# A change to a kernel

A Trainium2 kernel in raw Bass. Each change is traced through the code before it is run; then its result is given, and at the end why.

## The inputs

From the reference program:

~~~python
kernel_name = 'mk_seq_postln_d1_jaxref_r8_b17c87'
_drawn_inputs = setup_inputs
def setup_inputs(seed: int=0):
    np.random.seed(seed)
    _w = jnp.asarray
    def _L0_attn_setup():
        import jax, jax.numpy as jnp
        import numpy as np
        B, N, D = (8, 128, 512)
        H = 8
        HEAD_DIM = D // H
        E = HEAD_DIM // H
        key = jax.random.key(seed)
        ks = jax.random.split(key, 7)
        s = 0.02
        return {'x': jax.random.normal(ks[0], (B, N, D), dtype=jnp.float32), 'Wqk_w': jax.random.normal(ks[1], (2 * HEAD_DIM, D), dtype=jnp.float32) * s, 'Wqk_b': jnp.zeros((2 * HEAD_DIM,), dtype=jnp.float32), 'Wv_w': jax.random.normal(ks[2], (HEAD_DIM, D), dtype=jnp.float32) * s, 'Wv_b': jnp.zeros((HEAD_DIM,), dtype=jnp.float32), 'Wo_w': jax.random.normal(ks[3], (D, HEAD_DIM), dtype=jnp.float32) * s, 'Wo_b': jnp.zeros((D,), dtype=jnp.float32)}
    _L0_attn_in = _L0_attn_setup()
    def _L0_ffn_setup():
        import jax, jax.numpy as jnp
        import numpy as np
        H = 512
        I = 1792
        G = 128
        def dequant(q, s, g=G):
            O, In = q.shape
            return (q.reshape(O, In // g, g).astype(s.dtype) * s[:, :, None]).reshape(O, In)
        key = jax.random.key(seed)
        ks = jax.random.split(key, 7)
        x = jax.random.normal(ks[0], (2, 256, H), dtype=jnp.float32)
        def mk_qlinear(kq, ksc, out_d, in_d):
            q = jax.random.randint(kq, (out_d, in_d), -8, 8, dtype=jnp.int32)
            s = jax.random.uniform(ksc, (out_d, in_d // G), dtype=jnp.float32, minval=0.005, maxval=0.02)
            return (q, s)
        gate_q, gate_s = mk_qlinear(ks[1], ks[2], I, H)
        up_q, up_s = mk_qlinear(ks[3], ks[4], I, H)
        down_q, down_s = mk_qlinear(ks[5], ks[6], H, I)
        return {'x': x, 'gate_q': gate_q, 'gate_s': gate_s, 'up_q': up_q, 'up_s': up_s, 'down_q': down_q, 'down_s': down_s}
    _L0_ffn_in = _L0_ffn_setup()
    _d = {'L0_attn_x': _L0_attn_in['x'], 'L0_attn_Wqk_w': _L0_attn_in['Wqk_w'], 'L0_attn_Wqk_b': _L0_attn_in['Wqk_b'], 'L0_attn_Wv_w': _L0_attn_in['Wv_w'], 'L0_attn_Wv_b': _L0_attn_in['Wv_b'], 'L0_attn_Wo_w': _L0_attn_in['Wo_w'], 'L0_attn_Wo_b': _L0_attn_in['Wo_b'], 'L0_ffn_gate_q': _L0_ffn_in['gate_q'], 'L0_ffn_gate_s': _L0_ffn_in['gate_s'], 'L0_ffn_up_q': _L0_ffn_in['up_q'], 'L0_ffn_up_s': _L0_ffn_in['up_s'], 'L0_ffn_down_q': _L0_ffn_in['down_q'], 'L0_ffn_down_s': _L0_ffn_in['down_s']}
    _x0 = _d['L0_attn_x']
    _d['L0_attn_x'] = jax.random.normal(jax.random.fold_in(jax.random.key(seed), 1), (2, 1024, 512), dtype=_x0.dtype)
    del _x0
    return _d
def setup_inputs(seed=0):
    import zlib
    import numpy as np
    out = dict(_drawn_inputs(seed))
    spreads = {'L0_attn_Wqk_b': (0.0, 0.8), 'L0_attn_Wv_b': (0.0, 0.8), 'L0_attn_Wo_b': (0.0, 0.1)}
    factors = {'L0_attn_Wqk_w': 8.0, 'L0_attn_Wv_w': 8.0, 'L0_attn_Wo_w': 8.0}
    for name, (base, spread) in spreads.items():
        noise = np.random.default_rng([zlib.crc32(name.encode()), seed]).standard_normal(out[name].shape)
        drawn = base * np.exp(spread * noise) if base else spread * noise
        out[name] = jnp.asarray(drawn.astype(out[name].dtype))
    for name, factor in factors.items():
        out[name] = (out[name] * factor).astype(out[name].dtype)
    return out
~~~

## The kernel

This version passes the check below. Parts that the changes do not touch are left out, as marked.

~~~python
from contextlib import ExitStack
import numpy as np
import concourse.bass as bass
from concourse import mybir
ALU = mybir.AluOpType
ACT = mybir.ActivationFunctionType
F32 = mybir.dt.float32
F16 = mybir.dt.float16
I32 = mybir.dt.int32
AX = mybir.AxisListType
P = 128
B, N, D = 2, 1024, 512
T = B * N
H, E = 8, 8
HD = H * E
I = 1792
C = D // P
G = I // P
TB = 512
# ... lines 20 to 26 stand in the diff
PARTS = 4 * (1 + N // TB)
VC = 32
HG = 4
NG = H // HG
STEPS = NG * KT
# ... lines 32 to 38 stand in the diff
HELD = 4
# ... lines 40 to 46 stand in the diff
            return ctx.enter_context(nc.sbuf_tensor(name, shape, dt))
        def sem(name):
            return ctx.enter_context(nc.semaphore(name))
        stack = [sb(f"stack{b}", [P, 2 * TH * N], F16) for b in range(B)]
        qs = [stack[b][:, 0:TH * N].rearrange("p (k t n) -> p k t n", k=N // TB, t=TH) for b in range(B)]
        ks = [stack[b][:, TH * N:].rearrange("p (t n) -> p t n", t=TH) for b in range(B)]
# ... lines 53 to 61 left out
        gamma = sb("gamma", [P, B], F32)
        arena = sb("arena", [P, NB, C * TB], F32)
        xt = [arena[:, k, :].rearrange("p (c n) -> p c n", c=C) for k in range(2)]
        vst = [arena[:, 2 + b, :].rearrange("p (k h v) -> p k h v", k=KT, h=H) for b in range(B)]
        x1t = [arena[:, k, :].bitcast(F16).rearrange("p (t m n) -> p t m n", t=BT, n=P) for k in range(NB)]
        x1v = [arena[:, k, :].bitcast(F16).rearrange("p (t s c n) -> p s c t n", t=BT, s=2, c=C) for k in range(NB)]
        x1 = sb("x1", [P, T // P, D], F32)
# ... lines 69 to 72 left out
        wu = sb("wu", [P, C, I], F16)
        pbuf = sb("pbuf", [P, 4, 2 * TB], F32)
        sg = [pbuf[:, 0, k * TB:(k + 1) * TB] for k in range(2)]
        wob = sb("wob", [P, BT, D], F32)
# ... lines 77 to 83 stand in the diff
        gs_s, us_s = [scales[:, k * G * C:(k + 1) * G * C].rearrange("p (g c) -> p g c", g=G) for k in range(2)]
        ds_s = scales[:, 2 * G * C:].rearrange("p (c g) -> p c g", c=C)
# ... lines 86 to 89 left out
        ident = sb("ident", [P, P], F32)
        mhalf = sb("mhalf", [P, BT], F32)
# ... lines 92 to 99 stand in the diff
        mres = sb("mres", [P, HG * BT], F32)
        mp = sb("mp", [P, 2, 3 * HG * BT], F16)
        mrows = sb("mrows", [3 * HG * BT, 2, P], F16)
        ident16 = sb("ident16", [P, P], F16)
# ... lines 104 to 107 left out
        ps = ctx.enter_context(nc.psum_tensor("ps", [P, 8, TB], F32))
        bank = [ps[:, k, :] for k in range(8)]
        AVB = 6
        VTB = (3, AVB)
        gbank, ubank = (bank[4], bank[7]), (bank[5], bank[6])
        RING = (4, 5, 7)
        s_xt = [[sem(f"xt_loaded{k}_{c}") for c in range(C)] for k in range(2)]
        s_wqk = sem("qk_weights_loaded")
# ... lines 116 to 121 stand in the diff
        s_dq = sem("down_q_loaded")
        s_id = sem("identity_ready")
        s_fill = sem("stack1_filled")
        s_pick = sem("pick_columns_ready")
        s_zero = sem("v_zeroed")
# ... lines 127 to 140 left out
        s_low = sem("qk_low_ready")
        s_put = sem("rows_placed_in_psum")
# ... lines 143 to 149 stand in the diff
        s_mld = [sem(f"max_rows_in_stack{g}") for g in range(NG)]
        s_scf = sem("scores_full")
        s_exp = sem("exp_done")
        s_av = sem("av_step_done")
        s_ave = sem("av_evacuated")
        s_rec = sem("denominators_inverted")
        s_add = sem("attention_added")
# ... lines 157 to 174 left out
        s_tf = sem("results_turned")
        s_tr = sem("results_added")
# ... lines 177 to 221 stand in the diff
            return slice(part, part + 3, 2) if kind == 0 else slice(2 * part, 2 * part + 2)
        def place_rows(engine, jj):
            for kind in range(2):
                for part in range(2):
                    for slot in range(4)[half_slots(kind, part)]:
                        r, at = ROWS * jj + E * slot, kind * HD + jj * HD // 2
                        src = (high, low)[part][at:at + HD // 2, :]
                        if kind:
                            engine.dma_start(ks[1][r:r + E, :, :], src).then_inc(s_stk1[jj], 16)
# ... lines 231 to 234 left out
        def first_unit(n):
            u, r = divmod(n, H * BT * 2)
            g, r = divmod(r, FG)
            tt, r = divmod(r, BT * 4)
            qt, r = divmod(r, 4)
            half, jj = divmod(r, 2)
# ... lines 241 to 249 stand in the diff
                    blk = t // G - 1
                    turns[blk] = p
                    slots[p] = [[], [("turn", blk, 0)], [("turn", blk, 1)], [("turn", blk, 2), ("turn", blk, 3)]]
                elif t < TILES and t + LAG <= p:
# ... lines 254 to 258 left out
        slots, turns = slots_of_periods()
# ... lines 260 to 265 left out
        def _(sp):
            def load_xt(b):
                for k in range(2):
                    if b == 0 and k == 0:
                        sp.dma_start(wqk_s[:], wqkT).then_inc(s_wqk, 16)
                    for c in range(C):
                        q0 = (2 * b + k) * TB
                        sp.dma_start(xt[k][:, c, :], xT[c, :, q0:q0 + TB]).then_inc(s_xt[k][c], 16)
                    if b == 0 and k == 0:
                        sp.dma_start(bqk_s[:], bqk).then_inc(s_bqk, 16)
            load_xt(0)
            sp.dma_start(wv_s[:], wvT).then_inc(s_wv, 16)
            sp.dma_start(bv_s[:], bv).then_inc(s_wv, 16)
# ... lines 279 to 288 stand in the diff
                    sp.dma_start(qs[b][r:r + 3, k, 2 * g:2 * g + 2, :],
                                 mrows[6 * BT * jj:6 * BT * (jj + 1), f % 2, :]).then_inc(s_mld[g], 16)
            max_rows(0)
            sp.dma_start(gs_s[:], gs).then_inc(s_sc, 16)
            sp.dma_start(us_s[:], us).then_inc(s_sc, 16)
            sp.dma_start(ds_s[:], ds).then_inc(s_sc, 16)
            sp.dma_start(x1[:, 0:8, :], x[0:8].rearrange("t p n -> p t n")).then_inc(s_x[0], 16)
            sp.wait_ge(s_low, 3)
            sp.wait_ge(s_fill, 6)
            place_rows(sp, 1)
            max_rows(1)
            max_rows(2)
            max_rows(3)
            for jj in range(2):
                sp.wait_ge(s_stk1[jj], 16 * PARTS)
            sp.wait_ge(s_vt, B)
            sp.dma_start(x1[:, 8:16, :], x[8:16].rearrange("t p n -> p t n")).then_inc(s_x[1], 16)
            def turn_x1(u):
# ... lines 307 to 313 stand in the diff
                max_rows(f)
                if f == 5:
                    turn_x1(0)
            for u in range(1, NB):
                turn_x1(u)
            for blk in range(NB - 1):
                sp.wait_ge(s_res, BT * (blk + 1))
                sp.dma_start(out[blk * BT:(blk + 1) * BT].rearrange("t p n -> p t n"),
                             x1[:, blk * BT:(blk + 1) * BT, :]).then_inc(s_out, 16)
            for t in range(T // P - BT, T // P):
                sp.wait_ge(s_res, t + 1)
                sp.dma_start(out[t], x1[:, t, :]).then_inc(s_out, 16)
            sp.wait_ge(s_out, 16 * (NB - 1 + BT))
        @block.gpsimd
        def _(pool):
# ... lines 329 to 389 left out
            def x1_parts(u, t):
# ... lines 391 to 394 left out
                nc.gpsimd.tensor_copy(split[:, t, 0, :], x1[:, n, :]).then_inc(s_hi, 1)
# ... lines 396 to 398 left out
            def apply(n, done, tiles=range(BT)):
                pool.wait_ge(s_rstd, n + 1)
                for t in tiles:
                    x1_t = x1[:, (n % NB) * BT + t, :]
                    nc.gpsimd.tensor_scalar(x1_t, x1_t, mv[:, t, 0:1], rstd[:, t:t + 1], ALU.subtract, ALU.mult)\
# ... lines 404 to 415 stand in the diff
                        add_attention(u, t)
                if f == 4:
# ... lines 418 to 447 left out
        def _(act):
# ... lines 449 to 462 left out
            def high_parts(b):
# ... lines 464 to 466 left out
                for k in range(2):
                    cols = slice(k * TB, (k + 1) * TB)
                    if b:
# ... lines 470 to 472 left out
                        nc.scalar.activation(high[:, cols], qkf[:, cols], ACT.Copy).then_inc(s_high, 1)
# ... lines 474 to 476 left out
            def keep(n):
                kind, k, t = placed[n]
                act.wait_ge(s_put, n + 1)
                if kind:
                    nc.scalar.activation(ks[0][:, t, k * TB:(k + 1) * TB], bank[PUT[n % 3]], ACT.Identity,
# ... lines 482 to 516 stand in the diff
                    wo_out(u, k)
                if kind == "M":
                    max_out(u)
# ... lines 520 to 526 left out
                keep(n)
            project_v(0)
# ... lines 529 to 546 stand in the diff
                  .then_inc(s_gs[t % 2], 1)
            def silu(t):
# ... lines 549 to 553 left out
            def down_out(t, c):
                blk, i = divmod(t, G)
                act.wait_ge(s_df[c], t + 1)
                if i < G - 1:
                    dst, scl = bank[c], dr[:, c, i:i + 1]
                else:
                    dst, scl = y[:, blk % 2, c, :], ds_s[:, c, i:i + 1]
                    if blk >= 2:
                        act.wait_ge(s_tf, BT * (blk - 1))
# ... lines 563 to 570 stand in the diff
                if p < TILES:
                    scale_gate(p, 0)
# ... lines 573 to 583 left out
        def _(pe):
# ... lines 585 to 621 left out
            def put(n):
# ... lines 623 to 629 left out
                for part in range(2):
                    mm = nc.tensor.matmul(bank[PUT[n % 3]], pick[:, kind, part, t, :],
                                          (high, low)[part][:, k * TB:(k + 1) * TB], start=(part == 0), stop=(part == 1))
                mm.then_inc(s_put, 1)
            def first_pass(n):
                u, g, tt, qt, half, jj = first_unit(n)
                b, k = divmod(u, N // TB)
                t = 2 * g + tt
                if b == 0 and qt == 0 and jj == 0:
                    pe.wait_ge(s_kept, 3 * t + 2 + half if k == 0 else 3 * TH + t + 1)
                elif n == 2 * H * BT * 2:
# ... lines 641 to 677 stand in the diff
                b, k = divmod(u, N // TB)
# ... lines 679 to 686 stand in the diff
                    pe.wait_ge(s_projr, 6)
# ... lines 688 to 697 stand in the diff
                pe.wait_ge(s_exp, 2 * n + 2)
# ... lines 699 to 709 stand in the diff
            pe.wait_ge(s_still, 1)
            for _ in range(10):
                nc.tensor.matmul(bank[7], still[:, 0:P], still[:], start=True, stop=True)
# ... lines 713 to 724 left out
            for n, use in enumerate(before):
                ring_use(*use)
# ... lines 727 to 743 stand in the diff
                    pe.wait_ge(s_gs[t % 2], C * (t // 2) + c)
                for a in range(2):
                    mm = nc.tensor.matmul(gbank[t % 2], wg[:, c, i * P:(i + 1) * P], x1v[blk][:, a, c, :, :],
                                          start=(c == 0 and a == 0), stop=(a == 1), skip_group_check=True)
                mm.then_inc(s_gf[t % 2], 1)
            def up(t, c):
                blk, i = divmod(t, G)
# ... lines 751 to 757 stand in the diff
                mm.then_inc(s_uf[t % 2], 1)
            def down(t, c):
                blk, i = divmod(t, G)
                if c == 0:
# ... lines 762 to 768 stand in the diff
                    pe.wait_ge(s_tr, BT * (blk - 1) + c + 1)
                for a in range(2):
# ... lines 771 to 777 stand in the diff
                    mm = nc.tensor.transpose(bank[k][:, c * P:(c + 1) * P], y[:, blk % 2, c, k * P:(k + 1) * P],
                                             ident[:])
# ... lines 780 to 793 stand in the diff
                for k, (group, c) in enumerate(((gate, 0), (up, 0), (gate, 1), (up, 1))):
                    if p < TILES:
# ... lines 796 to 798 left out
                    slot(p, k)
        @block.vector
# ... lines 801 to 810 stand in the diff
                for k in range(2):
                    dve.wait_ge(s_projr, 3 * b + k + 1)
                    nc.vector.tensor_reduce(tops[:, k:k + 1], qkf[:, k * TB:(k + 1) * TB], AX.X, ALU.max,
# ... lines 814 to 816 left out
            def scale_row(b):
                dve.wait_ge(s_turned, b + 1)
                src = bank[3][0:1, 0:P].rearrange("p (a n) -> p a n", a=2)
                nc.vector.tensor_reduce(row[:, 0:2], src, AX.X, ALU.max).then_inc(s_row, 1)
# ... lines 821 to 835 left out
            def low_parts():
                dve.wait_ge(s_unit, 3)
                for k in range(2):
                    cols = slice(k * TB, (k + 1) * TB)
                    dve.wait_ge(s_high, k + 1)
                    nc.vector.scalar_tensor_tensor(out=low[:, cols], in0=qkf[:, cols], scalar=unit[:, 0:1],
                                                   in1=high[:, cols], op0=ALU.mult, op1=ALU.subtract).then_inc(s_low, 1)
            def place_v(b):
                dve.wait_ge(s_vt, b + 1)
                for k in range(2):
                    src = bank[VTB[b]].rearrange("p (t k h e) -> p t k h e", t=BT, k=2, h=H)[:, :, k, :, :]
                    nc.vector.tensor_copy(vst[b][:, k * BT:(k + 1) * BT, :, 0:E], src).then_inc(s_vc, 1)
# ... lines 848 to 871 stand in the diff
            def mean_variance(n):
                dve.wait_ge(s_bn, BT * (n + 1))
                if n > NB:
                    dve.wait_ge(s_res, BT * (n - NB))
# ... lines 876 to 886 left out
            def scale_ratios():
# ... lines 888 to 890 left out
                nc.vector.tensor_scalar(small[:], small[:], TINY * TINY / 4, TINY, ALU.is_lt, ALU.mult).then_inc(s_raw, 1)
                dve.wait_ge(s_raw, 2)
                nc.vector.tensor_tensor(scales[:], small[:], scales[:], ALU.add).then_inc(s_raw, 1)
# ... lines 894 to 896 left out
                for first, last, n in ((0, 2 * G * C, C), (2 * G * C, 3 * G * C, G)):
                    own, after, to = [tile[:, first:last].rearrange("p (a n) -> p a n", n=n)
                                      for tile in (scales, small, ratio)]
                    nc.vector.tensor_tensor(to[:, :, 0:n - 1], own[:, :, 0:n - 1], after[:, :, 1:n], ALU.mult)\
                      .then_inc(s_ratio, 1)
            row_maxima(0)
# ... lines 903 to 917 stand in the diff
                    row_maxima(1)
                if n == 38:
                    scale_row(1)
# ... lines 921 to 928 stand in the diff
                    for k in range(2):
# ... lines 930 to 936 stand in the diff
                if t == 0 and c == 0:
                    dve.wait_ge(s_ratio, 2)
                nc.vector.tensor_scalar(ubank[t % 2], ubank[t % 2], ur[:, t % G, c:c + 1], None, ALU.mult)\
                  .then_inc(s_us[t % 2], 1)
            def product(t):
                dve.wait_ge(s_uf[t % 2], C * (t // 2 + 1))
                dve.wait_ge(s_gs[t % 2], C * (t // 2 + 1))
                nc.vector.scalar_tensor_tensor(out=sg[t % 2], in0=ubank[t % 2], scalar=us_s[:, t % G, C - 1:C],
                                               in1=sg[t % 2], op0=ALU.mult, op1=ALU.mult).then_inc(s_us[t % 2], 1)
            def down_out(t, c):
                blk, i = divmod(t, G)
                dve.wait_ge(s_df[c], t + 1)
                if i < G - 1:
                    dst, scl = bank[c], dr[:, c, i:i + 1]
                else:
                    dst, scl = y[:, blk % 2, c, :], ds_s[:, c, i:i + 1]
                    if blk >= 2:
                        dve.wait_ge(s_tf, BT * (blk - 1))
                nc.vector.tensor_scalar(dst, bank[c], scl, None, ALU.mult).then_inc(s_dr[c], 1)
            def add_result(blk, k):
                n = BT * blk + k
                dve.wait_ge(s_tf, n + 1)
                nc.vector.tensor_tensor(x1[:, n, :], bank[k], x1[:, n, :], ALU.add).then_inc(s_tr, 1)
            def result_stats(blk, k):
                n = BT * blk + k
                dve.wait_ge(s_tr, n + 1)
# ... lines 963 to 970 stand in the diff
                        add_result(*args)
# ... lines 972 to 1005 left out
            for k in range(BT):
                x1_t = x1[:, (NB - 1) * BT + k, :]
                dve.wait_ge(s_rstd, 2 * NB + k)
                nc.vector.tensor_scalar(x1_t, x1_t, mv[:, k, 0:1], rstd[:, k:k + 1], ALU.subtract, ALU.mult)\
                  .then_inc(s_res, 1)
def kernel(L0_attn_x, L0_attn_Wqk_w, L0_attn_Wqk_b, L0_attn_Wv_w, L0_attn_Wv_b, L0_attn_Wo_w, L0_attn_Wo_b,
# ... lines 1012 to 1014 left out
    x = np.asarray(L0_attn_x).reshape(T, D)
    wqk, bqk = np.asarray(L0_attn_Wqk_w), np.asarray(L0_attn_Wqk_b)
# ... lines 1017 to 1025 stand in the diff
        "wqkT": wqk.T.reshape(C, P, 2 * HD).transpose(1, 0, 2),
# ... lines 1027 to 1033 stand in the diff
        "us": np.asarray(L0_ffn_up_s).reshape(G, P, C).transpose(1, 0, 2),
        "dq": np.asarray(L0_ffn_down_q).T.reshape(G, P, D),
        "ds": np.asarray(L0_ffn_down_s).reshape(C, P, G).transpose(1, 0, 2),
# ... lines 1037 to 1039 left out
    args = [nc.dram_tensor(name, a.shape, mybir.dt.from_np(a.dtype), kind="ExternalInput").ap()
# ... lines 1041 to 1045 left out
~~~

## The check

Each version is built for the chip and then run in the instruction-level simulator with its race detector on. The run must end, and the outputs must be finite and agree with the reference within bounds. A version can fail by a data race, a semaphore race, a deadlock, NaN or inf, wrong values, a read of memory that it has not written, or a refusal by the build. The simulator fills memory that was never written with NaN and refuses most reads of bytes that still belong to an earlier tile.

## Change 1, to the kernel above

~~~diff
--- before.py
+++ after.py
@@ -20,7 +20,6 @@
 NB = T // TB
 BT = TB // P
 KT = N // P
-KR = 96
 TH = H // 2
 ROWS = P // 2
 MROW = 4 * E
@@ -32,7 +31,7 @@
 ALL = NB * STEPS
 FG = HG * BT * 2
 FIRST = NB * NG * FG
-AHEAD = FG + 12
+AHEAD = FG + 14
 TILES = NB * G
 LAG = 3
 NM = 6
@@ -40,7 +39,7 @@
 TINY = 2.0 ** -62
 EPS = 1e-5
 MINUS_ONES = float(np.array([0xBC00BC00], np.uint32).view(np.float32)[0])
-def build(nc, x, xT, wqkT, bqk, wvT, bv, woT, gq, gs, uq, us, dq, ds, out):
+def build(nc, x, xT, wqkT, bqk, wvT, bv, woT, bo, gq, gs, uq, us, dq, ds, out):
     ctx = ExitStack()
     with ctx:
         def sb(name, shape, dt):
@@ -77,7 +76,7 @@
         split = sb("split", [P, BT, 2, D], F16)
         wqk_s = sb("wqk_s", [P, C, 2 * HD], F32)
         wv_s = sb("wv_s", [P, C, HD], F32)
-        wo_s = sb("wo_s", [KR, D], F32)
+        wo_s = sb("wo_s", [2 * HD, D], F32)
         bqk_s = sb("bqk_s", [P, 1], F32)
         bv_s = sb("bv_s", [P, 1], F32)
         scales = sb("scales", [P, 3 * G * C], F32)
@@ -92,8 +91,8 @@
         warm = sb("warm", [P, 1], F32)
         still = sb("still", [P, TB], F16)
         avt = sb("avt", [P, 2, TB], F32)
-        att = sb("att", [P, BT, KR], F32)
-        attT = sb("attT", [KR, TB], F32)
+        att = sb("att", [P, BT, HD], F32)
+        attT = sb("attT", [2 * HD, TB // 2], F32)
         rec = sb("rec", [P, BT, HG], F32)
         mxh = sb("mxh", [P, 2, HG * BT, 2], F32)
         mx = sb("mx", [P, 2, HG * BT], F32)
@@ -116,6 +115,8 @@
         s_bqk = sem("qk_bias_loaded")
         s_wv = sem("v_weights_loaded")
         s_wo = sem("out_weights_loaded")
+        s_bo = sem("out_bias_loaded")
+        s_xb = sem("bias_added_to_x")
         s_x = [sem(f"x_loaded{b}") for b in range(B)]
         s_gu = sem("gate_up_loaded")
         s_sc = sem("ffn_scales_loaded")
@@ -143,7 +144,11 @@
         s_kept = sem("rows_kept_in_stack0")
         s_stk1 = [sem(f"rows_in_stack1_half{jj}") for jj in range(2)]
         s_rf = sem("ring_full")
-        s_rr = {"dve": sem("ring_read_by_dve"), "act": sem("ring_read_by_act")}
+        s_rr = sem("first_pass_reduced")
+        s_m0 = sem("first_max_turn_read")
+        s_of = sem("turn_full")
+        s_out = sem("turn_read_by_act")
+        s_norm = sem("attention_normalised")
         s_mxc = sem("maxima_combined")
         s_msp = sem("maxima_split")
         s_mrow = sem("max_parts_ready")
@@ -177,45 +182,59 @@
         s_res = sem("result_ready")
         s_out = sem("output_stored")
         block = ctx.enter_context(nc.Block())
-        def ring_at(n):
-            first = [("first", AHEAD + 4 * n + j, 0) for j in range(4) if AHEAD + 4 * n + j < FIRST]
-            other = []
+        def firsts_at(n, pair):
+            m = AHEAD + 4 * n + 2 * pair
+            return range(m, min(m + 2, FIRST))
+        before = [("first", n) for n in range(AHEAD)]
+        before.insert(FG + 6, ("M", 0))
+        ring_order = before + [("first", n) for n in range(AHEAD, FIRST)]
+        ring_index = {use: i for i, use in enumerate(ring_order)}
+        def ring_bank(*use):
+            return bank[RING[ring_index[use] % 3]]
+        def ring_count(*use):
+            return ring_index[use] + 1
+        def wait_ring_read(engine, kind, n):
+            if kind == "first":
+                engine.wait_ge(s_rr, n + 1)
+            else:
+                engine.wait_ge(s_m0, 1)
+        def turns_at(n, pair):
+            if pair == 0:
+                return []
             f, r = divmod(n + 3, KT)
             if r == 0 and f < NB * NG:
-                other.append(("M", f, 0))
+                return [("M", f, 0)]
             f, r = divmod(n - 9, KT)
-            if r == 0 and 0 <= f:
-                other.append(("avT", f, 0))
+            if r == 0 and f >= 0:
+                return [("avT", f, 0)]
             u, r = divmod(n - STEPS, STEPS)
-            if 0 <= u < NB - 1:
-                if r == 2:
-                    other.append(("attT", u, 0))
-                if r in WO_AT:
-                    other.append(("wo", u, WO_AT.index(r)))
-            return first + other
-        WO_AT = (4, 6, 7, 8)
-        before = [("first", n, 0) for n in range(AHEAD)]
-        before.insert(FG + 4, ("M", 0, 0))
-        tail = [("avT", NB * NG - 1, 0), ("attT", NB - 1, 0)] + [("wo", NB - 1, k) for k in range(BT)]
-        ring_order = before + [use for n in range(ALL) for use in ring_at(n)]
-        BEFORE_TAIL = len(ring_order)
-        ring_order = ring_order + tail
-        ring_index = {use: i for i, use in enumerate(ring_order)}
-        def ring_bank(*use):
-            i = ring_index[use]
-            return bank[RING[i % 3] if i < BEFORE_TAIL else (i - BEFORE_TAIL) % C]
-        def ring_count(*use):
-            return ring_index[use] + 1
-        def reader(use):
-            return "act" if use[0] in ("attT", "wo", "M") else "dve"
-        read_counts = []
-        for i, use in enumerate(ring_order):
-            read_counts.append(1 + sum(reader(other) == reader(use) for other in ring_order[:i]))
-        def wait_read(engine, *use):
-            engine.wait_ge(s_rr[reader(use)], read_counts[ring_index[use]])
-        def wait_ring_read(engine, end):
-            for name in ("dve", "act"):
-                engine.wait_ge(s_rr[name], sum(reader(use) == name for use in ring_order[:end]))
+            if 0 <= u < NB - 1 and r == 2:
+                return [("attT", u, 0)]
+            if 0 <= u < NB - 1 and r in WO_AT:
+                return [("wo", u, WO_AT.index(r))]
+            return []
+        WO_AT = (3, 4)
+        tail = [("avT", NB * NG - 1, 0), ("attT", NB - 1, 0), ("wo", NB - 1, 0), ("wo", NB - 1, 1)]
+        def in_shared_banks():
+            order = []
+            for n in range(ALL):
+                for pair in range(2):
+                    order += [("scores", n, pair)] + turns_at(n, pair)
+            return order + tail
+        shared = in_shared_banks()
+        shared_index = {use: i for i, use in enumerate(shared)}
+        all_turns = [use for use in shared if use[0] != "scores"]
+        turn_count = {use: i + 1 for i, use in enumerate(all_turns)}
+        out_count = {use: i + 1 for i, use in enumerate(use for use in all_turns if use[0] != "avT")}
+        def shared_banks(*use):
+            return 2 * (shared_index[use] % 2)
+        def wait_shared_read(engine, kind, n, k):
+            if kind == "scores":
+                engine.wait_ge(s_exp, 2 * n + k + 1)
+            elif kind == "avT":
+                engine.wait_ge(s_norm, n + 1)
+            else:
+                engine.wait_ge(s_out, out_count[kind, n, k])
         placed = [use for t in range(TH) for use in ((1, 0, t), (0, 0, t), (1, 1, t))] + [(0, 1, t) for t in range(TH)]
         PUT = (0, 1, AVB)
         def half_slots(kind, part):
@@ -241,9 +260,9 @@
             return u, g, tt, qt, half, jj
         def slots_of_periods():
             slots, turns, t = {}, {}, 0
-            ring = {0: [[tail[0]], [], [tail[1]], []], 1: [[use] for use in tail[2:6]]}
+            last = {0: [[], [tail[0]], [], [tail[1]]], 1: [[], [tail[2]], [], [tail[3]]]}
             for p in range(2 * TILES):
-                slots[p] = [[("ring", *use) for use in uses] for uses in ring.get(p, [[]] * C)]
+                slots[p] = [[("tail", *use) for use in uses] for uses in last.get(p, [[]] * C)]
                 if p < HELD or len(turns) == NB:
                     continue
                 if t and t % G == 0 and t // G - 1 not in turns:
@@ -279,10 +298,14 @@
             sp.wait_ge(s_proj, 3)
             load_xt(1)
             sp.dma_start(wo_s[:], woT).then_inc(s_wo, 16)
+            sp.dma_start(wob[:, 0, :], bo).then_inc(s_bo, 16)
             def max_rows(f):
                 u, g = divmod(f, NG)
-                sp.wait_ge(s_rr["act"], read_counts[ring_index["M", f, 0]])
-                sp.wait_ge(s_rf, ring_count("first", (f + 1) * FG - 1, 0))
+                if f:
+                    sp.wait_ge(s_out, out_count["M", f, 0])
+                else:
+                    sp.wait_ge(s_m0, 1)
+                sp.wait_ge(s_rf, ring_count("first", (f + 1) * FG - 1))
                 b, k = divmod(u, N // TB)
                 for jj in range(2):
                     r = ROWS * jj + MROW
@@ -307,7 +330,7 @@
                 for t in range(BT):
                     sp.wait_ge(s_lo, BT * u + t + 1)
                     if u >= 2 and t == 0:
-                        sp.wait_ge(s_av, (u - 1) * 2 * STEPS)
+                        sp.wait_ge(s_av, 2 * (u - 1) * 2 * STEPS)
                     sp.dma_start_transpose(x1t[u][:, t, :, :], split[:, t, :, :].rearrange("p s d -> p (s d)"))\
                         .then_inc(s_x1t[u], 16)
             for f in range(4, NB * NG):
@@ -404,12 +427,19 @@
                       .then_inc(done, 1)
             def add_attention(u, t):
                 n = BT * u + t
-                if t == 0:
-                    pool.wait_ge(s_x[u * TB // N], 16)
-                wait_read(pool, "wo", u, t)
+                pool.wait_ge(s_xb, u * TB // N + 1)
+                pool.wait_ge(s_out, out_count["wo", u, t // 2])
                 nc.gpsimd.tensor_tensor(x1[:, n, :], wob[:, t, :], x1[:, n, :], ALU.add).then_inc(s_add, 1)
+            def add_bias(b):
+                pool.wait_ge(s_bo, 16)
+                pool.wait_ge(s_x[b], 16)
+                half = x1[:, b * N // P:(b + 1) * N // P, :]
+                nc.gpsimd.tensor_tensor(half, half, wob[:, 0:1, :].to_broadcast([P, N // P, D]), ALU.add)\
+                  .then_inc(s_xb, 1)
             for f in range(1, NB * NG):
                 split_max(f)
+                if f <= B:
+                    add_bias(f - 1)
                 u, odd = divmod(f - 3, 2)
                 if f >= 3 and odd == 0:
                     for t in range(BT):
@@ -482,35 +512,41 @@
                                          bias=kbias[:]).then_inc(s_kept, 1)
                 else:
                     nc.scalar.activation(qs[0][:, k, t, :], bank[PUT[n % 3]], ACT.Copy).then_inc(s_kept, 1)
-            def exps(n):
-                for pair in range(2):
-                    pi = 2 * n + pair
-                    act.wait_ge(s_scf, pi + 1)
-                    if n >= 2:
-                        act.wait_ge(s_av, n - 1)
-                    nc.scalar.activation(pbuf[:, pi % 4, :].rearrange("p (a n) -> p a n", a=2),
-                                         ps[:, 2 * (pi % 2):2 * (pi % 2) + 2, :], ACT.Exp,
-                                         scale=gamma[:, n // (ALL // B):n // (ALL // B) + 1]).then_inc(s_exp, 1)
-            def av_out(f):
-                act.wait_ge(s_av, (f + 1) * KT)
-                if f >= 2:
-                    act.wait_ge(s_rf, ring_count("avT", f - 2, 0))
-                nc.scalar.activation(avt[:, f % 2, :], bank[AVB], ACT.Copy).then_inc(s_ave, 1)
+            def exps(n, pair):
+                pi, at = 2 * n + pair, shared_banks("scores", n, pair)
+                act.wait_ge(s_scf, pi + 1)
+                if n >= 2 and pair == 0:
+                    act.wait_ge(s_av, 2 * (n - 1))
+                nc.scalar.activation(pbuf[:, pi % 4, :].rearrange("p (a n) -> p a n", a=2), ps[:, at:at + 2, :], ACT.Exp,
+                                     scale=gamma[:, n // (ALL // B):n // (ALL // B) + 1]).then_inc(s_exp, 1)
+            def av_out(f, half):
+                act.wait_ge(s_av, 2 * (f + 1) * KT - 1 + half)
+                if f >= 2 and half == 0:
+                    act.wait_ge(s_of, turn_count["avT", f - 2, 0])
+                cols = slice(half * TB // 2, (half + 1) * TB // 2)
+                nc.scalar.activation(avt[:, f % 2, cols], bank[AVB][:, cols], ACT.Copy).then_inc(s_ave, 1)
+            def first_max_out():
+                act.wait_ge(s_rf, ring_count("M", 0))
+                nc.scalar.activation(mrows[:, 0, :], ring_bank("M", 0)[0:3 * HG * BT, :].bitcast(F16)[:, 0:P],
+                                     ACT.Copy).then_inc(s_m0, 1)
             def max_out(f):
-                act.wait_ge(s_rf, ring_count("M", f, 0))
+                act.wait_ge(s_of, turn_count["M", f, 0])
                 if f >= 2:
                     act.wait_ge(s_mld[f % NG], 16 * 2 * (f // NG))
-                nc.scalar.activation(mrows[:, f % 2, :], ring_bank("M", f, 0)[0:3 * HG * BT, :].bitcast(F16)[:, 0:P],
-                                     ACT.Copy).then_inc(s_rr["act"], 1)
-            def wo_out(u, t):
-                act.wait_ge(s_rf, ring_count("wo", u, t))
+                src = bank[shared_banks("M", f, 0)][0:3 * HG * BT, :].bitcast(F16)[:, 0:P]
+                nc.scalar.activation(mrows[:, f % 2, :], src, ACT.Copy).then_inc(s_out, 1)
+            def wo_out(u, k):
+                act.wait_ge(s_of, turn_count["wo", u, k])
                 if u:
-                    act.wait_ge(s_add, BT * (u - 1) + t + 1)
-                nc.scalar.activation(wob[:, t, :], ring_bank("wo", u, t), ACT.Copy).then_inc(s_rr["act"], 1)
+                    act.wait_ge(s_add, BT * (u - 1) + 2 * k + 2)
+                elif k == 0:
+                    act.wait_ge(s_xb, B)
+                at = shared_banks("wo", u, k)
+                nc.scalar.activation(wob[:, 2 * k:2 * k + 2, :], ps[:, at:at + 2, :], ACT.Copy).then_inc(s_out, 1)
             def att_out(u):
-                act.wait_ge(s_rf, ring_count("attT", u, 0))
-                nc.scalar.activation(attT[:], ring_bank("attT", u, 0)[0:KR, :], ACT.Copy).then_inc(s_rr["act"], 1)
-            def ring_use(kind, u, k):
+                act.wait_ge(s_of, turn_count["attT", u, 0])
+                nc.scalar.activation(attT[:], bank[shared_banks("attT", u, 0)][:, 0:TB // 2], ACT.Copy).then_inc(s_out, 1)
+            def turn_out(kind, u, k):
                 if kind == "attT":
                     att_out(u)
                 if kind == "wo":
@@ -529,18 +565,20 @@
             for n in range(3, len(placed)):
                 keep(n)
             project_qk(1)
-            max_out(0)
+            first_max_out()
             project_v(1)
             high_parts(1)
             for n in range(ALL):
-                exps(n)
-                if n and n % KT == 0:
-                    av_out(n // KT - 1)
-                for use in ring_at(n):
-                    ring_use(*use)
-            av_out(NB * NG - 1)
+                for pair in range(2):
+                    exps(n, pair)
+                    if n and n % KT == 0:
+                        av_out(n // KT - 1, pair)
+                    for use in turns_at(n, pair):
+                        turn_out(*use)
+            for half in range(2):
+                av_out(NB * NG - 1, half)
             act.wait_ge(s_ratio, 2)
-            act.wait_ge(s_av, ALL)
+            act.wait_ge(s_av, 2 * ALL)
             def scale_gate(t, c):
                 act.wait_ge(s_gf[t % 2], C * (t // 2) + c + 1)
                 nc.scalar.activation(gbank[t % 2], gbank[t % 2], ACT.Copy, scale=gr[:, t % G, c:c + 1])\
@@ -563,8 +601,8 @@
                 nc.scalar.activation(dst, bank[c], ACT.Copy, scale=scl).then_inc(s_dr[c], 1)
             def slot(p, k):
                 for what, *args in slots[p][k]:
-                    if what == "ring":
-                        ring_use(*args)
+                    if what == "tail":
+                        turn_out(*args)
                     if what == "down" and down_by_act(args[1]):
                         down_out(*args)
             for p in range(PERIODS):
@@ -641,37 +679,44 @@
                     for half1 in s_stk1:
                         pe.wait_ge(half1, 16 * PARTS)
                 rows = slice(ROWS * jj, ROWS * (jj + 1))
-                nc.tensor.matmul(ring_bank("first", n, 0), qs[b][rows, k, t, qt * P:(qt + 1) * P],
+                nc.tensor.matmul(ring_bank("first", n), qs[b][rows, k, t, qt * P:(qt + 1) * P],
                                  ks[b][rows, t, half * TB:(half + 1) * TB], start=True, stop=True).then_inc(s_rf, 1)
-            def ring_use(kind, u, k):
-                i = ring_index[kind, u, k]
-                if 3 <= i < BEFORE_TAIL:
-                    wait_read(pe, *ring_order[i - 3])
-                if (kind, u, k) == tail[0]:
-                    pe.wait_ge(s_exp, 2 * ALL)
-                if i >= BEFORE_TAIL + C:
-                    wait_read(pe, *ring_order[i - C])
-                dst = ring_bank(kind, u, k)
+            def turn_maxima(f, dst):
+                pe.wait_ge(s_mrow, f + 1)
+                return nc.tensor.transpose(dst[0:3 * HG * BT, :].bitcast(F16)[:, 0:P], mp[:, f % 2, :], ident16[:])
+            def ring_use(kind, n):
+                i = ring_index[kind, n]
+                if i >= 3:
+                    wait_ring_read(pe, *ring_order[i - 3])
                 if kind == "first":
-                    first_pass(u)
-                    return
+                    first_pass(n)
+                else:
+                    turn_maxima(0, ring_bank("M", 0)).then_inc(s_rf, 1)
+            def turn(kind, u, k):
+                i = shared_index[kind, u, k]
+                wait_shared_read(pe, *shared[i - 2])
+                at = shared_banks(kind, u, k)
+                dst = bank[at]
                 if kind == "M":
-                    pe.wait_ge(s_mrow, u + 1)
-                    mm = nc.tensor.transpose(dst[0:3 * HG * BT, :].bitcast(F16)[:, 0:P], mp[:, u % 2, :], ident16[:])
+                    mm = turn_maxima(u, dst)
                 elif kind == "avT":
-                    pe.wait_ge(s_ave, u + 1)
+                    pe.wait_ge(s_ave, 2 * (u + 1))
                     for t in range(BT):
                         mm = nc.tensor.transpose(dst[:, t * P:(t + 1) * P], avt[:, u % 2, t * P:(t + 1) * P], ident[:])
                 elif kind == "attT":
-                    wait_read(pe, "avT", NG * u + 1, 0)
-                    for t in range(BT):
-                        mm = nc.tensor.transpose(dst[0:KR, t * P:(t + 1) * P], att[:, t, :], ident[:])
+                    pe.wait_ge(s_norm, NG * (u + 1))
+                    for t in range(0, BT, 2):
+                        mm = nc.tensor.transpose(dst[:, t * HD:(t + 2) * HD],
+                                                 att[:, t:t + 2, :].rearrange("p t n -> p (t n)"), ident[:])
                 else:
                     if k == 0:
                         pe.wait_ge(s_wo, 16)
-                        wait_read(pe, "attT", u, 0)
-                    mm = nc.tensor.matmul(dst, attT[:, k * P:(k + 1) * P], wo_s[:], start=True, stop=True)
-                mm.then_inc(s_rf, 1)
+                        pe.wait_ge(s_out, out_count["attT", u, 0])
+                    for j in range(2):
+                        rows = slice(j * HD, (j + 1) * HD)
+                        mm = nc.tensor.matmul(bank[at + j], attT[rows, k * P:(k + 1) * P], wo_s[rows, :],
+                                              start=True, stop=True)
+                mm.then_inc(s_of, 1)
             def scores(n, pair):
                 u, s = divmod(n, STEPS)
                 g, kt = divmod(s, KT)
@@ -679,8 +724,9 @@
                 pi = 2 * n + pair
                 if kt == 0 and pair == 0:
                     pe.wait_ge(s_mld[g], 16 * 2 * (u + 1))
+                at = shared_banks("scores", n, pair)
                 if pi >= 2:
-                    pe.wait_ge(s_exp, pi - 1)
+                    wait_shared_read(pe, *shared[shared_index["scores", n, pair] - 2])
                 elif pi == 0:
                     pe.wait_ge(s_projr, 5)
                 else:
@@ -688,10 +734,10 @@
                     pe.wait_ge(s_unit, 6)
                 for j in range(2):
                     rows, t = slice(ROWS * j, ROWS * (j + 1)), 2 * g + pair
-                    mm = nc.tensor.matmul(bank[2 * (pi % 2) + j], ks[b][rows, t, kt * P:(kt + 1) * P],
+                    mm = nc.tensor.matmul(bank[at + j], ks[b][rows, t, kt * P:(kt + 1) * P],
                                           qs[b][rows, k, t, :], start=True, stop=True)
                 mm.then_inc(s_scf, 1)
-            def av(n):
+            def av(n, half):
                 u, s = divmod(n, STEPS)
                 g, kt = divmod(s, KT)
                 b = u * TB // N
@@ -699,11 +745,12 @@
                 if n == 0:
                     pe.wait_ge(s_vc, 2 * B)
                 if kt == 0 and n:
-                    pe.wait_ge(s_ave, n // KT)
+                    pe.wait_ge(s_ave, 2 * (n // KT) - 1 + half)
+                lo, hi = half * TB // 2, (half + 1) * TB // 2
                 for j in range(HG):
-                    mm = nc.tensor.matmul(bank[AVB][j * VC:(j + 1) * VC, :], vst[b][:, kt, g * HG + j, :],
-                                          pbuf[:, (2 * n + j // 2) % 4, (j % 2) * TB:(j % 2 + 1) * TB],
-                                          start=(kt == 0), stop=(kt == KT - 1))
+                    mm = nc.tensor.matmul(bank[AVB][j * VC:(j + 1) * VC, lo:hi], vst[b][:, kt, g * HG + j, :],
+                                          pbuf[:, (2 * n + j // 2) % 4, (j % 2) * TB + lo:(j % 2) * TB + hi],
+                                          start=(kt == 0 and half == 0), stop=(kt == KT - 1), skip_group_check=True)
                 mm.then_inc(s_av, 1)
             def piece(p):
                 p[0](*p[1:])
@@ -727,17 +774,16 @@
                 if later and (n < closely or n % 2):
                     piece(later.pop(0))
             for n in range(ALL):
-                uses = ring_at(n)
-                early = 2 if uses and uses[0][0] == "first" else 0
-                scores(n, 0)
-                for use in uses[0:early]:
-                    ring_use(*use)
-                scores(n, 1)
-                for use in uses[early:]:
-                    ring_use(*use)
-                if n:
-                    av(n - 1)
-            av(ALL - 1)
+                for pair in range(2):
+                    scores(n, pair)
+                    for m in firsts_at(n, pair):
+                        ring_use("first", m)
+                    for use in turns_at(n, pair):
+                        turn(*use)
+                    if n:
+                        av(n - 1, pair)
+            for half in range(2):
+                av(ALL - 1, half)
             def gate(t, c):
                 blk, i = divmod(t, G)
                 if t >= 2 or c:
@@ -751,7 +797,7 @@
                 if t >= 2 or c:
                     pe.wait_ge(s_us[t % 2], C * (t // 2) + c)
                 elif t == 1:
-                    pe.wait_ge(s_ave, NB * NG)
+                    pe.wait_ge(s_ave, 2 * NB * NG)
                 for a in range(2):
                     mm = nc.tensor.matmul(ubank[t % 2], wu[:, c, i * P:(i + 1) * P], x1v[blk][:, a, c, :, :],
                                           start=(c == 0 and a == 0), stop=(a == 1), skip_group_check=True)
@@ -762,7 +808,7 @@
                     pe.wait_ge(s_ml, t + 1)
                 if t == 0 and c == 0:
                     pe.wait_ge(s_dq, 32)
-                    wait_ring_read(pe, len(ring_order))
+                    pe.wait_ge(s_out, len(out_count))
                 if t:
                     pe.wait_ge(s_dr[c], t)
                 if i == 0 and blk:
@@ -771,7 +817,7 @@
                     mm = nc.tensor.matmul(bank[c], wd[:, i, c * P:(c + 1) * P], mparts[:, a, t % NM, :],
                                           start=(i == 0 and a == 0), stop=(a == 1), skip_group_check=True)
                 mm.then_inc(s_df[c], 1)
-            def turn(blk, k):
+            def turn_result(blk, k):
                 for c in range(C):
                     if k == 0:
                         pe.wait_ge(s_dr[c], G * (blk + 1))
@@ -780,14 +826,14 @@
                 mm.then_inc(s_tf, 1)
             def slot(p, k):
                 for what, *args in slots[p][k]:
-                    if what == "ring":
-                        ring_use(*args)
+                    if what == "tail":
+                        turn(*args)
                     elif what == "down":
                         down(*args)
                     else:
-                        turn(*args)
+                        turn_result(*args)
             pe.wait_ge(s_gu, 16 * 2 * C)
-            wait_ring_read(pe, BEFORE_TAIL)
+            wait_ring_read(pe, "first", FIRST - 1)
             for p in range(PERIODS):
                 if p < TILES and p % G == 0:
                     pe.wait_ge(s_x1t[p // G], 16 * BT)
@@ -801,10 +847,8 @@
         def _(dve):
             nc.vector.memset(still[:].bitcast(F32), 1.0).then_inc(s_still, 1)
             nc.vector.memset(mhalf[:], -0.5).then_inc(s_const, 1)
-            nc.vector.memset(att[:], 0.0).then_inc(s_zero, 1)
             nc.vector.memset(arena[:, 2:4, :], 0.0).then_inc(s_zero, 1)
-            dve.wait_ge(s_zero, 2)
-            nc.vector.memset(att[:, :, HD:HD + 1], 1.0)
+            dve.wait_ge(s_zero, 1)
             for b in range(B):
                 nc.vector.memset(vst[b][:, :, :, E:E + 1], float(HD) ** 0.5)
             def row_maxima(b):
@@ -848,24 +892,26 @@
             def reduce(n):
                 u, g, tt, qt, half, jj = first_unit(n)
                 f, qh = NG * u + g, (2 * jj + tt) * BT + qt
-                dve.wait_ge(s_rf, ring_count("first", n, 0))
-                nc.vector.tensor_reduce(mxh[:, f % 2, qh, half:half + 1], ring_bank("first", n, 0), AX.X, ALU.max)\
-                  .then_inc(s_rr["dve"], 1)
+                dve.wait_ge(s_rf, ring_count("first", n))
+                nc.vector.tensor_reduce(mxh[:, f % 2, qh, half:half + 1], ring_bank("first", n), AX.X, ALU.max)\
+                  .then_inc(s_rr, 1)
             def combine(f):
-                wait_read(dve, "first", (f + 1) * FG - 1, 0)
-                if f >= 2:
-                    dve.wait_ge(s_rf, ring_count("M", f - 2, 0))
+                wait_ring_read(dve, "first", (f + 1) * FG - 1)
+                if f == 2:
+                    dve.wait_ge(s_rf, ring_count("M", 0))
+                elif f > 2:
+                    dve.wait_ge(s_of, turn_count["M", f - 2, 0])
                 nc.vector.tensor_tensor(mx[:, f % 2, :], mxh[:, f % 2, :, 0], mxh[:, f % 2, :, 1], ALU.max)\
                   .then_inc(s_mxc, 1)
             def normalise(f):
-                dve.wait_ge(s_rf, ring_count("avT", f, 0))
+                dve.wait_ge(s_of, turn_count["avT", f, 0])
                 g = f % NG
-                src = ring_bank("avT", f, 0).rearrange("p (t h v) -> p t h v", t=BT, h=HG)
+                src = bank[shared_banks("avT", f, 0)].rearrange("p (t h v) -> p t h v", t=BT, h=HG)
                 nc.vector.reciprocal(rec[:], src[:, :, :, E]).then_inc(s_rec, 1)
                 dve.wait_ge(s_rec, f + 1)
                 dst = att[:, :, g * HG * E:(g + 1) * HG * E].rearrange("p t (h e) -> p t h e", h=HG)
                 nc.vector.tensor_tensor(dst, src[:, :, :, 0:E], rec[:].unsqueeze(3).to_broadcast([P, BT, HG, E]),
-                                        ALU.mult).then_inc(s_rr["dve"], 1)
+                                        ALU.mult).then_inc(s_norm, 1)
             def attention_stats(u, t):
                 dve.wait_ge(s_add, BT * u + t + 1)
                 nc.vector.bn_stats(st[:, t, :], x1[:, u * BT + t, :]).then_inc(s_bn, 1)
@@ -903,15 +949,13 @@
             scale_row(0)
             place_scales(0)
             low_parts()
-            def ring_use(kind, u, k):
-                if kind == "first":
-                    reduce(u)
-                    if (u + 1) % FG == 0:
-                        combine(u // FG)
-                elif kind == "avT":
-                    normalise(u)
+            def first(n):
+                reduce(n)
+                if (n + 1) % FG == 0:
+                    combine(n // FG)
             for n, use in enumerate(before):
-                ring_use(*use)
+                if use[0] == "first":
+                    first(use[1])
                 if n == 7:
                     place_v(0)
                 if n == 32:
@@ -921,8 +965,12 @@
                 if n == 43:
                     place_scales(1)
             for n in range(ALL):
-                for use in ring_at(n):
-                    ring_use(*use)
+                for pair in range(2):
+                    for m in firsts_at(n, pair):
+                        first(m)
+                    for kind, f, _ in turns_at(n, pair):
+                        if kind == "avT":
+                            normalise(f)
                 if n == 0:
                     place_v(1)
                 if n in (STEPS + 9, STEPS + 10):
@@ -930,7 +978,7 @@
                         attention_stats(0, 2 * (n - STEPS - 9) + k)
                 if n == STEPS + 10:
                     mean_variance(0)
-                if n == STEPS:
+                if n == ALL - KT:
                     scale_ratios()
             def scale_up(t, c):
                 dve.wait_ge(s_uf[t % 2], C * (t // 2) + c + 1)
@@ -963,8 +1011,9 @@
                 nc.vector.bn_stats(st[:, k, :], x1[:, n, :]).then_inc(s_bn, 1)
             def slot(p, k):
                 for what, *args in slots[p][k]:
-                    if what == "ring":
-                        ring_use(*args)
+                    if what == "tail":
+                        if args[0] == "avT":
+                            normalise(args[1])
                     elif what == "down" and not down_by_act(args[1]):
                         down_out(*args)
                     elif what == "turn" and args[0] < NB - 1:
@@ -1017,9 +1066,8 @@
     wqk = wqk.reshape(TH, 2, E, 2, D).transpose(3, 1, 2, 0, 4).reshape(2 * HD, D)
     bqk = bqk.reshape(TH, 2, E, 2).transpose(3, 1, 2, 0).reshape(2 * HD, 1)
     bv = np.asarray(L0_attn_Wv_b)
-    wo = np.zeros((KR, D), np.float32)
-    wo[0:HD] = np.asarray(L0_attn_Wo_w).T
-    wo[HD] = np.asarray(L0_attn_Wo_b)
+    wo = np.asarray(L0_attn_Wo_w).T
+    bo = np.asarray(L0_attn_Wo_b).reshape(1, D)
     arrays = {
         "x": x.reshape(T // P, P, D),
         "xT": x.T.reshape(C, P, T),
@@ -1027,7 +1075,8 @@
         "bqk": bqk,
         "wvT": np.asarray(L0_attn_Wv_w).T.reshape(C, P, HD).transpose(1, 0, 2),
         "bv": np.concatenate([bv, bv]).reshape(2 * HD, 1),
-        "woT": wo,
+        "woT": np.concatenate([wo, wo]),
+        "bo": np.broadcast_to(bo, (P, D)),
         "gq": np.asarray(L0_ffn_gate_q).T.reshape(C, P, I),
         "gs": np.asarray(L0_ffn_gate_s).reshape(G, P, C).transpose(1, 0, 2),
         "uq": np.asarray(L0_ffn_up_q).T.reshape(C, P, I),
~~~

### Trace

1. The hunks in order.
- Constants: KR goes, AHEAD becomes FG+14 = 46.
- `build` gains `bo`. `wo_s` becomes [128, D], `att` [P, 4, 64], `attT` [128, 256].
- New semaphores: `s_bo`, `s_xb`, `s_rr` (single), `s_m0`, `s_of`, `s_out` ("turn_read_by_act"), `s_norm`.
- Scheduling: banks 4, 5, 7 keep the first passes and M 0. The other turns move into bank pairs 0-1 and 2-3, alternating with the scores.
- SP: a load of `bo` into `wob[:, 0, :]`; `max_rows` waits on `s_out` or `s_m0`; `turn_x1` doubles its `s_av` value.
- Pool: `add_bias(b)` is new, and `add_attention` waits on `s_xb` and `s_out`.
- ACT: `exps` and `av_out` split by pair and half; `wo_out` evacuates two banks, with a new `s_xb` wait.
- PE: `turn`, the halved `av`, two Wo matmuls by row halves, `turn_result`.
- DVE: memsets of `att` removed, `reduce`/`combine`/`normalise` use the new counts, `scale_ratios` moves to n = ALL-8.
- Host: `woT` is stacked twice, `bo` is broadcast to [P, D].

2. Numbers: NB = 4, BT = 4, KT = 8, NG = 2, STEPS = 16, ALL = 64, FG = 32, FIRST = 256. M f sits at n = 8f-3: 5, 13, 21, 29, and so on. avT f sits at n = 8f+9. attT 0 sits at 18. wo(0,0) sits at 19 and wo(0,1) at 20, all at pair 1. No two turns of one n collide: modulo 8 the residues are 5, 1, 2, 3, 4.

3. Is the alternation of shared banks consistent? At n = 5 the order is scores(5,0), scores(5,1), M1, scores(6,0). Index 12 for M1 uses banks 0-1, and it waits for index 10, scores(5,0): `s_exp` ≥ 11. scores(6,0) at index 13 waits for index 11, scores(5,1), on `s_exp` ≥ 12. scores(6,1) at index 14 waits on M1 by `s_out` ≥ 1. Each user waits on the previous user of its own pair, so this closes.

4. Operands of the new Wo path. The attT transpose takes `att[:, t:t+2, :]` flattened to [128, 128] and yields two 128-column blocks. Tile 2k+j then sits on rows 64j to 64j+63 in columns 128k on. The matmuls use `attT[rows, k*P:(k+1)*P]` with `wo_s[rows, :]`, both at start partition 64j, and write bank at+j. `wo_out` copies those two banks into `wob[:, 2k:2k+2, :]`. Tile numbers agree. The removed ones column of `att` carried the bias, which `add_bias` now supplies. `att` columns 0-63 are all written by the two `normalise` calls before `s_norm` ≥ 2(u+1), so the missing memset leaves nothing unwritten.

5. The name `s_out`. After the new `s_out = sem("turn_read_by_act")`, the unchanged `s_out = sem("output_stored")` rebinds it before the engine functions are traced. All uses then share one semaphore. ACT adds 7 (M1-7) + 4 (attT) + 8 (wo) = 19. The stores add 7 × 16 = 112, for 131 in all. The turn waits come before any store, so they hold. The final `sp.wait_ge(s_out, 16 * (NB - 1 + BT))` asks for 112, and 19 + 6 × 16 = 115 satisfies it with any one store outstanding. Different subsets of increments can meet that wait: a semaphore race, placed at the very end.

6. AV halves in bank 6. Does PE write half 0 of group 1 while ACT reads half 1 of group 0? `av(8, 0)` waits for `s_exp` ≥ 18 and `s_ave` ≥ 2·1-1+0 = 1. ACT's order is `exps(8,1)`, which makes `s_exp` 18, then `av_out(0, 1)`, which reads columns 256-511 of bank 6. Neither orders the other. The columns differ but bank and partitions are the same. The Trainium skill's page "PSUM — Partial Sum Buffer" says two engines on one bank and quadrant collide even at disjoint columns. That is a possible bank conflict at n = 9. Whether this checker reports disjoint columns cannot be told from the code. The bits themselves work: half 0 starts and clears the bank's bits, and half 1 then overwrites at kt = 0.

7. `add_bias` and the new wait in `wo_out`. Before wo(0,0) overwrites `wob[:, 0:2, :]`, ACT does `elif k == 0: act.wait_ge(s_xb, B)`, that is `s_xb` ≥ 2. This protects the bias held in `wob[:, 0, :]`. What does the second increment need? Pool's `add_bias(1)`, called at f = 2, does `pool.wait_ge(s_x[b], 16)` with b = 1. `s_x[1]` is raised only by SP's load of `x1[:, 8:16, :]`.

8. Where does SP issue that load? The unchanged sequence is `max_rows(1)`, `max_rows(2)`, `max_rows(3)`, the `s_stk1` waits, `sp.wait_ge(s_vt, B)`, then the load. `max_rows(3)` waits `s_out` ≥ out_count["M", 3, 0]. The order without avT is M1 (n=5), M2 (13), attT 0 (18), wo(0,0) (19), wo(0,1) (20), M3 (21), so the value is 6.

9. Can `s_out` be 6 by then? ACT has raised it to 3 on reaching wo(0,0) at n = 19. The other increments at that stage would be output stores, which SP issues much later in its program, so the shared name of step 5 does not help. ACT stands at `s_xb` ≥ 2 and can reach `max_out(3)` at n = 21 only afterwards. Pool stands at `s_x[1]`, and SP at `s_out` ≥ 6. The cycle is ACT → Pool → SP → ACT. It holds on every schedule, since each link is program order or a single increment source. The old `wo_out(0, t)` had no `s_xb` wait for u = 0, so the old SP order was harmless.

10. Remaining places. `turn_x1` for u ≥ 2 waits 2(u-1)·32 = 64(u-1), and `s_av` reaches 32 per 16 steps, so it asks for block 2u-3: 64 (n = 32) at u = 2, 128 at u = 3. Both are reachable. The ring wait before FFN is `s_rr` ≥ 256, which equals FIRST. `ubank[1]` is bank 6 and waits `s_ave` ≥ 16, the full count. These close.

11. Ranking. The wait cycle at n = 19 is certain. The bank 6 overlap at n = 9 comes earlier but depends on timing and on how the checker treats disjoint columns. The final `s_out` ambiguity is never reached. The forecast is a run that stops at wo(0,0), with ACT, Pool and SP waiting on each other.

Verdict before the run: it deadlocks (chance of passing: 2 in 100).

### Result

The version failed with a data race.

~~~text
PsumBankConflict: PSUM bank conflict (core 0): PE WRITE(ps) and the earlier Activation READ(ps) both use PSUM bank 6, partitions 0-31, and nothing orders them: the earlier instruction is Activation instruction #49 and engine PE is only synchronized with Activation instructions through #47.
Prior Instruction I-890 : ACT Activation wait:S[av_step_done]>=15 out=[dt.float32@avt_set:[[1024, 128], [1, 256]]] in=[dt.float32@ps_set+3072:[[4096, 128], [1, 256]], 0, 1, 0] func=ActivationFunctionType.Copy  update:S[av_evacuated]++1
Current Instruction I-2579 :  PE Matmult wait:S[exp_done]>=16 out=[dt.float32@ps_set+3328:[[4096, 32], [1, 256]]] in=[dt.float32@pbuf_set+2304:[[4096, 128], [1, 256]], dt.float32@arena_set+5888:[[8192, 128], [1, 32]]] start_tensor_calc=False stop_tensor_calc=True tile_size=(128, 32) tile_position=(0, 0) 
~~~

## Trying a fix

Step 6 found the bank 6 overlap; the message shows its mirror: `av_out(0, 0)`, released by `s_av` at 15, reads columns 0-255 while `av(7, 1)`, waiting `s_exp` 16, writes 256-511. Both directions need full-bank waits. Steps 5 and 7-9's faults are mended too.

~~~diff
--- before.py
+++ after.py
@@ -181,5 +181,5 @@
         s_tr = sem("results_added")
         s_res = sem("result_ready")
-        s_out = sem("output_stored")
+        s_stored = sem("output_stored")
         block = ctx.enter_context(nc.Block())
         def firsts_at(n, pair):
@@ -322,9 +322,9 @@
             max_rows(1)
             max_rows(2)
-            max_rows(3)
             for jj in range(2):
                 sp.wait_ge(s_stk1[jj], 16 * PARTS)
             sp.wait_ge(s_vt, B)
             sp.dma_start(x1[:, 8:16, :], x[8:16].rearrange("t p n -> p t n")).then_inc(s_x[1], 16)
+            max_rows(3)
             def turn_x1(u):
                 for t in range(BT):
@@ -343,9 +343,9 @@
                 sp.wait_ge(s_res, BT * (blk + 1))
                 sp.dma_start(out[blk * BT:(blk + 1) * BT].rearrange("t p n -> p t n"),
-                             x1[:, blk * BT:(blk + 1) * BT, :]).then_inc(s_out, 16)
+                             x1[:, blk * BT:(blk + 1) * BT, :]).then_inc(s_stored, 16)
             for t in range(T // P - BT, T // P):
                 sp.wait_ge(s_res, t + 1)
-                sp.dma_start(out[t], x1[:, t, :]).then_inc(s_out, 16)
-            sp.wait_ge(s_out, 16 * (NB - 1 + BT))
+                sp.dma_start(out[t], x1[:, t, :]).then_inc(s_stored, 16)
+            sp.wait_ge(s_stored, 16 * (NB - 1 + BT))
         @block.gpsimd
         def _(pool):
@@ -521,5 +521,5 @@
                                      scale=gamma[:, n // (ALL // B):n // (ALL // B) + 1]).then_inc(s_exp, 1)
             def av_out(f, half):
-                act.wait_ge(s_av, 2 * (f + 1) * KT - 1 + half)
+                act.wait_ge(s_av, 2 * (f + 1) * KT)
                 if f >= 2 and half == 0:
                     act.wait_ge(s_of, turn_count["avT", f - 2, 0])
@@ -746,5 +746,5 @@
                     pe.wait_ge(s_vc, 2 * B)
                 if kt == 0 and n:
-                    pe.wait_ge(s_ave, 2 * (n // KT) - 1 + half)
+                    pe.wait_ge(s_ave, 2 * (n // KT))
                 lo, hi = half * TB // 2, (half + 1) * TB // 2
                 for j in range(HG):
~~~

ACT reads bank 6 only after both halves of the last step, and PE restarts it only after both reads; `av(7, 1)` needs nothing behind `av_out(0, 0)`, so no cycle arises. Loading `x1[:, 8:16, :]` before `max_rows(3)` lets `s_xb` reach 2 before `wo_out(0, 0)`. The stores get their own semaphore. The main risk is in left-out lines: storage sharing with `x1` and the order of the tail. Chance of passing: 72 in 100.

The patched version passed the check.

The run confirms that the patched waits order bank 6; the patched version was not run on a chip. The patch cures the fault. It gives up the overlap of one half's evacuation with the other half's matmuls; the split into halves stays. The load moved ahead of `max_rows(3)` and the separate `s_stored` were not tested alone, so the run does not prove either one necessary.

## Why change 1 failed

The deciding rule is in the Trainium skill's "PSUM — Partial Sum Buffer": two engines may not be on one bank and quadrant at once, disjoint columns included. By that page overlapping accesses raise an error and can corrupt the read, so a run on the chip could end with that error and wrong data (not run). Before the change `act.wait_ge(s_av, (f + 1) * KT)`, with one increment per complete step, protected these lines.

The trace in hindsight. Step 6 applied the right rule but to the later pair `av(8, 0)` against `av_out(0, 1)`, which is also unordered. It did not carry the rule back to n = 8, and it left open whether disjoint columns are reported. They are.

Step 11 ranked the fault below the deadlock as timing-dependent. The race detector looks for missing order, so a conflict at n = 8 precedes a stop at n = 19.

The deadlock of steps 7 to 9 holds by the printed waits but was not reached in a run. The patched version removes it by loading `x1[:, 8:16, :]` before `max_rows(3)`. The `s_out` rebinding of step 5 is gone too, through `s_stored`. The counts of both stand on recounting.

To carry over. When a PSUM bank's evacuation is split into column halves released by partial counts, check each half's read against the other half's matmuls: disjoint columns of one bank and quadrant still need an order between engines. Rank such a missing order where the loop first reaches it, ahead of a later deadlock.
